# A change to a kernel

A Trainium2 kernel in raw Bass. Each change is traced through the code before it is run; then its result is given, and at the end why.

## The inputs

From the reference program:

~~~python
kernel_name = 'mk_macaron_d1_jaxref_r8_1eaaf5'
_drawn_inputs = setup_inputs
def setup_inputs(seed: int=0):
    np.random.seed(seed)
    _w = jnp.asarray
    def _L0_attn_setup():
        import jax, jax.numpy as jnp
        import numpy as np
        key = jax.random.key(seed)
        ks = jax.random.split(key, 5)
        Bsz, T, d = (8, 256, 128)
        x = jax.random.normal(ks[0], (Bsz, T, d), dtype=jnp.float32)
        W_in = jax.random.normal(ks[1], (d, d), dtype=jnp.float32) * (1.0 / np.sqrt(d))
        b_in = jnp.zeros((d,), dtype=jnp.float32)
        log_A = -jnp.ones((d,), dtype=jnp.float32)
        B_vec = jax.random.normal(ks[2], (d,), dtype=jnp.float32) * 0.05
        C = jax.random.normal(ks[3], (d, d), dtype=jnp.float32) * 0.05
        D = jnp.zeros((d,), dtype=jnp.float32)
        return {'x': x, 'W_in': W_in, 'b_in': b_in, 'log_A': log_A, 'B_vec': B_vec, 'C': C, 'D': D}
    _L0_attn_in = _L0_attn_setup()
    def _L0_ffn_setup():
        import jax, jax.numpy as jnp
        import numpy as np
        NUM_EXPERTS = 8
        EXPERT_CAPACITY = 2.0
        key = jax.random.key(seed)
        k1, k2, k3, k4 = jax.random.split(key, 4)
        B, T, C, H, E = (4, 512, 128, 512, NUM_EXPERTS)
        x = jax.random.normal(k1, (B, T, C), jnp.float32)
        gate_w = jax.random.normal(k2, (C, E), jnp.float32) * 0.02
        w1 = jax.random.normal(k3, (E, C, H), jnp.float32) * 0.02
        w2 = jax.random.normal(k4, (E, H, C), jnp.float32) * 0.02
        return {'x': x, 'gate_w': gate_w, 'w1': w1, 'w2': w2}
    _L0_ffn_in = _L0_ffn_setup()
    _d = {'L0_attn_x': _L0_attn_in['x'], 'L0_attn_W_in': _L0_attn_in['W_in'], 'L0_attn_b_in': _L0_attn_in['b_in'], 'L0_attn_log_A': _L0_attn_in['log_A'], 'L0_attn_B_vec': _L0_attn_in['B_vec'], 'L0_attn_C': _L0_attn_in['C'], 'L0_attn_D': _L0_attn_in['D'], 'L0_ffn_gate_w': _L0_ffn_in['gate_w'], 'L0_ffn_w1': _L0_ffn_in['w1'], 'L0_ffn_w2': _L0_ffn_in['w2']}
    _x0 = _d['L0_attn_x']
    _d['L0_attn_x'] = jax.random.normal(jax.random.fold_in(jax.random.key(seed), 1), (16, 256, 128), dtype=_x0.dtype)
    del _x0
    return _d
def setup_inputs(seed=0):
    import zlib
    import numpy as np
    out = dict(_drawn_inputs(seed))
    spreads = {'L0_attn_b_in': (0.0, 2.0), 'L0_attn_log_A': (-1.0, 0.6), 'L0_attn_D': (0.0, 0.1)}
    factors = {'L0_ffn_gate_w': 5.288, 'L0_ffn_w1': 4.719, 'L0_ffn_w2': 4.641}
    for name, (base, spread) in spreads.items():
        noise = np.random.default_rng([zlib.crc32(name.encode()), seed]).standard_normal(out[name].shape)
        drawn = base * np.exp(spread * noise) if base else spread * noise
        out[name] = jnp.asarray(drawn.astype(out[name].dtype))
    for name, factor in factors.items():
        out[name] = (out[name] * factor).astype(out[name].dtype)
    return out
~~~

## The kernel

This version passes the check below. Parts that the changes do not touch are left out, as marked.

~~~python
import numpy as np
from contextlib import ExitStack, contextmanager
import concourse.bass as bass
from concourse import mybir
FP32 = mybir.dt.float32
FP16 = mybir.dt.float16
INT32 = mybir.dt.int32
UINT32 = mybir.dt.uint32
ALU = mybir.AluOpType
ACT = mybir.ActivationFunctionType
AX = mybir.AxisListType
RED = bass.bass_isa.ReduceOp
class Chain:
    def __init__(self, eng, sem):
        self.eng, self.sem = eng, sem
        self.base, self.local, self.offset = 0, 0, 0
    def counted(self, instruction):
        instruction.then_inc(self.sem, 1)
        self.local += 1
    def hold(self):
        self.eng.wait_ge(self.sem, self.offset + self.base + self.local)
    def link(self, instruction):
        self.counted(instruction)
        self.hold()
    @contextmanager
    def loop(self, start, end, links):
        self.base, self.local = self.base + self.local, 0
        with self.eng.Fori(start, end) as i:
            self.offset = i * links
            self.base -= start * links
            yield i
            assert self.local == links, (self.local, links)
            self.base += start * links
        self.base, self.local, self.offset = self.base + (end - start) * links, 0, 0
def macaron_kernel(nc, x_d, w_in_d, b_in_d, log_a_d, b_vec_d, c_d, d_d, gate_d, w1_d, w2_d, out_d):
    B, T, C = x_d.shape
    E, _, H = w1_d.shape
    P = 128
    TH = T // P
    CAP = 2 * T // E
    HB = B // 2
    NPH = 4
    NCH = 4
    CB = HB // NCH
    CT = CB * TH
    HT = HB * TH
    PAIRS = E // 2
    HC = H // P
    UNITS = 2 * PAIRS * 2
    SLOTS = HB * CAP
    ROUNDS = CAP // 8
    assert C == P and SLOTS == 512 and 2 * CAP == P and HC == 4 and NCH == PAIRS
    EPS = 1e-5
    LN_SCALE = 2.0 ** 10
    GATE_TOP = 2.0 ** 13
    W_TOP = 2.0 ** 15
    H_SCALE = 2.0 ** -4
    Y_SCALE = 2.0 ** -15
    H_CREDIT = 4
    O_CREDIT = 4
    EXP_BITS = 0x7F800000
# ... lines 62 to 64 left out
    with ctx:
        def sb(name, shape, dt=FP32):
            return ctx.enter_context(nc.sbuf_tensor(name, shape, dt))
        def sem(name):
            return ctx.enter_context(nc.semaphore(name))
        x = sb("x", [P, B * TH, C])
        w1f = sb("w1f", [P, E, H])
        w2f = sb("w2f", [P, E, HC, C])
        hf = w1f[:, :, :].rearrange("p e h -> p (e h)").rearrange("p (u s) -> p u s", u=4)
        w1s = sb("w1s", [P, 2, E, H], FP16)
        w2s = sb("w2s", [P, 2, E, HC, C], FP16)
# ... lines 76 to 91 left out
        amax_all = sb("amax_all", [P, 4])
        pow2 = sb("pow2", [P, 4])
        scale = sb("scale", [P, 4])
# ... lines 95 to 123 left out
        RW = HB * E
# ... lines 125 to 142 left out
        ps = ctx.enter_context(nc.psum_tensor("ps", [P, 8, 512], FP32))
        Y_BANK, TY_BANK, SIDE_BANK, SCORE_BANK = 4, 5, 6, 7
        FINAL_BANKS = [0, 1, 2, 3, SIDE_BANK, SCORE_BANK, 0, 1]
# ... lines 146 to 154 left out
        w_shared, w_scaled = sem("w_shared"), sem("w_scaled")
        w_high, w1_split, w2_split = sem("w_high"), sem("w1_split"), sem("w2_split")
        gate_high, gate_split = sem("gate_high"), sem("gate_split")
        loga_exp = sem("loga_exp")
        dve_chain, act_chain, pool_chain = sem("dve_chain"), sem("act_chain"), sem("pool_chain")
# ... lines 160 to 175 left out
        CREDIT = 2
        def tiles_of(half, i):
            return bass.ds(half * HT + i * CT, CT) if not isinstance(i, int) else slice(half * HT + i * CT, half * HT + (i + 1) * CT)
        def at(i, n):
            return bass.ds(i, n) if not isinstance(i, int) else slice(i, i + n)
        def att_part(part):
            return slice(0, CT) if part == 0 else slice(CT, HT)
        block = ctx.enter_context(nc.Block())
        @block.sync
        def _(sp):
# ... lines 186 to 189 left out
            for k in range(NCH):
                sp.dma_start(x[:, k * CT:(k + 1) * CT, :], xv[:, k * CT:(k + 1) * CT, :]).then_inc(x_in[k], 16)
            sp.dma_start(w1f[:, :, :], w1_d.rearrange("e c h -> c e h")).then_inc(w1_in, 16)
            sp.dma_start(w2f[:, :, :, :], w2_d.rearrange("e (k p) c -> p e k c", p=P)).then_inc(w2_in, 16)
            sp.dma_start(x[:, HT:2 * HT, :], xv[:, HT:2 * HT, :]).then_inc(x_in[NCH], 16)
            sp.dma_start(w_in[:, :], w_in_d).then_inc(att_in, 16)
# ... lines 196 to 206 left out
            sp.wait_ge(out_sent, (2 + NCH) * 16)
        @block.gpsimd
        def _(pool):
            chain = Chain(pool, pool_chain)
            chain.link(nc.gpsimd.memset(ident[:, :], 0.0))
            chain.link(nc.gpsimd.affine_select(out=ident[:, :], in_=ident[:, :], compare_op=ALU.not_equal,
                                               fill=1.0, base=0, pattern=[[-1, P]], channel_multiplier=1))
            nc.gpsimd.tensor_copy(ident16[:, :], ident[:, :]).then_inc(consts, 1)
            nc.gpsimd.memset(half_neg[:, :], -0.5).then_inc(consts, 1)
            nc.gpsimd.iota(iota[:, :], pattern=[[1, T]], base=0, channel_multiplier=0,
                           allow_small_or_imprecise_dtypes=True).then_inc(consts, 1)
            pool.wait_ge(consts, 3)
            def ffn_rstd(c, k=0):
                pool.wait_ge(ln_var, c + 1)
                nc.gpsimd.tensor_tensor(rstd[:, k, :], var_eps[:, k, :], half_neg[:, 0:CT], ALU.pow).then_inc(ln_rstd, 1)
            def att_rstd_pool(p, part):
                pool.wait_ge(att_var, (p - 1) * 2 + part + 1)
                t = att_part(part)
                nc.gpsimd.tensor_tensor(rstd_a[:, t], var_eps_a[:, t], half_neg[:, t], ALU.pow).then_inc(att_rstd, 1)
            def att_skip(a, half, i):
                pool.wait_ge(z_ready, a + 1)
                if not (isinstance(a, int) and a == 0):
                    pool.wait_ge(xd_added, a)
                tiles = tiles_of(half, i)
                chain.link(nc.gpsimd.tensor_tensor(zd[:, :, :], za[:, :, :],
                                                   d_row[:, :].unsqueeze(1).broadcast_to([P, CT, C]), ALU.mult))
                nc.gpsimd.tensor_tensor(x[:, tiles, :], x[:, tiles, :], zd[:, :, :], ALU.add).then_inc(xd_added, 1)
            def xn_part(c, i, z=zf):
                pool.wait_ge(xn_high, c + 1)
                hi, lo = (xn[:, part, at(i * CT, CT), :] for part in range(2))
                nc.gpsimd.tensor_tensor(lo, z[:, :, :], hi, ALU.subtract).then_inc(xn_ready, 1)
            def y_low(p, i):
                for g in range(2):
                    pool.wait_ge(y_high, (p * PAIRS + i) * 2 + g + 1)
                    hi, lo = (ys[:, part, 4 * g:4 * g + 4, at(i, 1), :] for part in range(2))
                    nc.gpsimd.tensor_tensor(lo, yf[:, g, :, :].unsqueeze(2), hi, ALU.subtract).then_inc(y_split, 1)
            def x_update(p, b, k):
                pool.wait_ge(o_copied, O_CREDIT + p * HB + b + 1)
                xs = x[:, at((p % 2) * HT + b * TH, TH), :]
                nc.gpsimd.tensor_tensor(xs, xs, xo[:, k, :, :], ALU.add).then_inc(x_updated, 1)
            pool.nop().then_inc(y_split, CREDIT)
            pool.nop().then_inc(x_updated, O_CREDIT)
            pool.wait_ge(gate_max, 1)
            nc.gpsimd.partition_all_reduce(amax_all[:, 2:3], amax[:, 2:3], P, RED.max).then_inc(gate_shared, 1)
            for i in range(NCH):
                ffn_rstd(i, i)
                if i >= 1:
                    xn_part(i - 1, i - 1, za if i % 2 == 0 else zf)
            xn_part(NCH - 1, NCH - 1, za)
            for k, squares in enumerate((w1_squares, w2_squares)):
                pool.wait_ge(squares, 1)
                nc.gpsimd.partition_all_reduce(amax_all[:, k:k + 1], amax[:, k:k + 1], P, RED.add).then_inc(w_shared, 1)
            pool.wait_ge(w_high, 1)
            nc.gpsimd.tensor_tensor(w1s[:, 1, :, :], w1f[:, :, :], w1s[:, 0, :, :], ALU.subtract).then_inc(w1_split, 1)
            pool.wait_ge(w_high, 2)
            nc.gpsimd.tensor_tensor(w2s[:, 1, :, :, :], w2f[:, :, :, :], w2s[:, 0, :, :, :], ALU.subtract).then_inc(w2_split, 1)
            for p in range(NPH):
                half, nxt = p - 1, (p + 1) * NCH
                with_att, with_ffn = p in (1, 2), p < NPH - 1
                if with_att:
                    att_rstd_pool(p, 0)
                    att_skip(half * NCH, half, 0)
                    att_rstd_pool(p, 1)
                if with_ffn:
                    ffn_rstd(nxt)
                with pool.Fori(0, PAIRS - 1) if not with_att else chain.loop(0, PAIRS - 1, 1) as i:
                    if with_ffn:
                        xn_part(nxt + i, i)
                    if with_att:
                        att_skip(half * NCH + i + 1, half, i + 1)
                    if with_ffn:
                        ffn_rstd(nxt + i + 1)
                    y_low(p, i)
                if with_ffn:
                    y_low(p, PAIRS - 1)
                    for b in range(HB):
                        x_update(p, b, b % O_CREDIT)
        @block.scalar
        def _(act):
            chain = Chain(act, act_chain)
            def tables(function):
                nc.scalar.activation(act_spare[:, :], half_neg[:, 0:1], function)
            def xt_copy(c, k=0):
                act.wait_ge(xt_ready, c + 1)
                nc.scalar.copy(xt[:, k, :, :, :], xt_banks[k]).then_inc(xt_copied, 1)
            def zt_copy(a):
                act.wait_ge(zt_ready, a + 1)
                nc.scalar.copy(zt[:, :], side).then_inc(zt_copied, 1)
            def bt_make(a):
                act.wait_ge(u_ready, a + 1)
                if not (isinstance(a, int) and a == 0):
                    act.wait_ge(hseq_ready, a)
                nc.scalar.activation(bt[:, :], side, ACT.Identity, bias=b_times_b[:, :],
                                     scale=b_vec[:, :]).then_inc(bt_ready, 1)
            def softmax_exp(ph):
                act.wait_ge(sdiff_ready, ph + 1)
                nc.scalar.activation(sexp[:, :, :], sdiff[:, :, :], ACT.Exp, scale=exp_scale[:, :]).then_inc(sexp_ready, 1)
            def turned_copy(p, b, k):
                act.wait_ge(turned, p * HB + b + 1)
                if not (p == 0 and isinstance(b, int) and b < 2):
                    act.wait_ge(gathered, p * HB + b - 1)
                nc.scalar.copy(onehot_t[:, k, :, :].rearrange("p h s -> p (h s)"),
                               ps[:, Y_BANK + k, :].bitcast(FP16)).then_inc(turned_copied, 1)
            def high_copy(p, b, k):
                act.wait_ge(gathered, p * HB + b + 1)
                nc.scalar.copy(xin[:, 0, :, at(b, 1), :],
                               ps[:, 2 * k, :].rearrange("p (e o s) -> p e o s", e=E, o=1)).then_inc(high_copied, 1)
            def gelu(p, i, u):
                n = p * UNITS + i * 4 + u
                act.wait_ge(up_done, n + 1)
                act.wait_ge(h_low, n + 1)
                nc.scalar.activation(hf[:, u, :], ps[:, 2 * (u % 2):2 * (u % 2) + 2, :].rearrange("p a b -> p (a b)"),
                                     ACT.Gelu, scale=gelu_scale[:, :]).then_inc(gelu_done, 1)
            def high(p, i, u):
                n = p * UNITS + i * 4 + u
                if u in act_high[p]:
                    act.wait_ge(gelu_done, CREDIT + n + 1)
                    nc.scalar.activation(hs[:, u, 0, :], hf[:, u, :], ACT.Copy, scale=h_scale[:, :]).then_inc(h_high, 1)
            def y_high_copy(p, i):
                for g in range(2):
                    act.wait_ge(y_weighed, CREDIT + (p * PAIRS + i) * 2 + g + 1)
                    nc.scalar.copy(ys[:, 0, 4 * g:4 * g + 4, at(i, 1), :], yf[:, g, :, :].unsqueeze(2)).then_inc(y_high, 1)
            def y_copy(p, i, k):
                act.wait_ge(down_done, p * E + i * 2 + k + 1)
                nc.scalar.copy(yt[:, :, k, :], ps[:, Y_BANK, :].rearrange("p (b s) -> p b s", b=HB)).then_inc(y_copied, 1)
            def o_copy(p, b, k):
                act.wait_ge(scattered, p * HB + b + 1)
                act.wait_ge(x_updated, p * HB + b + 1)
                nc.scalar.activation(xo[:, k, :, :], ps[:, k, 0:TH * C].rearrange("p (h c) -> p h c", h=TH), ACT.Copy,
                                     scale=out_scale[:, :]).then_inc(o_copied, 1)
            act.nop().then_inc(o_copied, O_CREDIT)
            act.nop().then_inc(high_copied, CREDIT)
            act.nop().then_inc(gelu_done, CREDIT)
            act.nop().then_inc(y_copied, 1)
            act.wait_ge(gate_scaled, 1)
            nc.scalar.activation(gws[:, 0, :], gwf[:, :], ACT.Copy, scale=scale[:, 2:3]).then_inc(gate_high, 1)
            junk = hs[:, :, :, :].rearrange("p u a s -> p (u a s)")[:, 0:E * H]
            xt_copy(0)
            act.wait_ge(w1_in, 16)
            nc.scalar.activation(junk, w1f[:, :, :].rearrange("p e h -> p (e h)"), ACT.Square,
                                 accum_out=amax[:, 0:1]).then_inc(w1_squares, 1)
            for i in range(1, NCH):
                if i >= 2:
                    act.wait_ge(scored, i - 1)
                xt_copy(i, i % 2)
            softmax_exp(0)
            act.wait_ge(att_in, 6 * 16)
            nc.scalar.activation(exp_a[:, :], log_a[:, :], ACT.Exp).then_inc(loga_exp, 1)
            for k, (wf, ws) in enumerate(((w1f[:, :, :], w1s[:, 0, :, :]), (w2f[:, :, :, :], w2s[:, 0, :, :, :]))):
                act.wait_ge(w_scaled, k + 1)
                chain.link(nc.scalar.activation(wf, wf, ACT.Copy, scale=scale[:, k:k + 1]))
                nc.scalar.copy(ws, wf).then_inc(w_high, 1)
            for p in range(NPH):
                turned_copy(p, 0, 0)
                turned_copy(p, 1, 1)
                with act.Fori(0, HB // 2 - 1) as i:
                    high_copy(p, 2 * i, 0)
                    turned_copy(p, 2 * i + 2, 0)
                    high_copy(p, 2 * i + 1, 1)
                    turned_copy(p, 2 * i + 3, 1)
                high_copy(p, HB - 2, 0)
                high_copy(p, HB - 1, 1)
                att, nxt = (p - 1) * NCH, (p + 1) * NCH
                with_att, with_ffn = p in (1, 2), p < NPH - 1
                gelu(p, 0, 0)
                if with_att:
                    zt_copy(att)
                high(p, 0, 0)
                gelu(p, 0, 1)
                if with_att:
                    bt_make(att)
                high(p, 0, 1)
                for u in range(2, 4):
                    gelu(p, 0, u)
                    high(p, 0, u)
                with act.Fori(0, PAIRS - 1) as i:
                    gelu(p, i + 1, 0)
                    y_copy(p, i, 0)
# ... lines 385 to 411 left out
        def _(dve):
            chain = Chain(dve, dve_chain)
            link = chain.link
            def carry():
                nc.vector.tensor_scalar(carrier[:, :], half_neg[:, 0:1], 1.0, None, ALU.mult)
            def statistics(tile, st):
                for t in range(st.shape[1]):
                    last = nc.vector.bn_stats(st[:, t, :], x[:, tile + t, :])
                link(last)
            def variance(st, m, ve, ready, scale=1.0):
                for t in range(st.shape[1]):
                    last = nc.vector.bn_aggr(m[:, t, :], st[:, t, :])
                link(last)
                nc.vector.tensor_scalar(ve, m[:, :, 1], EPS, scale, ALU.add, ALU.mult).then_inc(ready, 1)
            def normalise(half, i, m, r, z, first=0):
                for t in range(CT):
                    last = nc.vector.tensor_scalar(z[:, t, :], x[:, half * HT + i * CT + t, :], m[:, at(first + t, 1), 0],
                                                   r[:, at(first + t, 1)], ALU.subtract, ALU.mult)
                return last
            def ffn_stats(half, i, k=0):
                statistics(half * HT + i * CT, stats[:, k])
            def ffn_var(k=0):
                variance(stats[:, k], mv[:, k], var_eps[:, k, :], ln_var, LN_SCALE ** -2)
            def ffn_norm(c, half, i, k=0, z=zf, p=0):
                dve.wait_ge(ln_rstd, c + 1)
                if not isinstance(c, int):
                    dve.wait_ge(xn_ready, NCH + p * (NCH - 1) + i)
                elif c >= NCH:
                    dve.wait_ge(xn_ready, NCH + (p + 1) * (NCH - 1))
                elif c >= 2:
                    dve.wait_ge(xn_ready, c - 1)
                link(normalise(half, i, mv[:, k], rstd[:, k, :], z))
                nc.vector.tensor_copy(xn[:, 0, at(i * CT, CT), :], z[:, :, :]).then_inc(xn_high, 1)
            def xn_low(p, i):
                dve.wait_ge(xn_high, (p + 2) * NCH)
                hi, lo = (xn[:, part, i * CT:(i + 1) * CT, :] for part in range(2))
                nc.vector.tensor_tensor(lo, zf[:, :, :], hi, ALU.subtract).then_inc(xn_last, 1)
                dve.wait_ge(xn_last, p + 1)
            def att_stats(half, part):
                t = att_part(part)
                statistics(half * HT + t.start, stats_a[:, t])
                variance(stats_a[:, t], mv_a[:, t], var_eps_a[:, t], att_var)
            def att_norm(a, half, i):
                if isinstance(i, int):
                    dve.wait_ge(att_rstd, half * 2 + 1)
                else:
                    dve.wait_ge(att_rstd, half * 2 + 2)
                if not (isinstance(a, int) and a == 0):
                    dve.wait_ge(xd_added, a)
                    dve.wait_ge(zt_ready, a)
                normalise(half, i, mv_a, rstd_a, za, i * CT).then_inc(z_ready, 1)
            def scan_constants():
                dve.wait_ge(loga_exp, 1)
                link(nc.vector.memset(decay[:, :], -1.0))
                nc.vector.tensor_scalar(b_times_b[:, :], b_in[:, :], b_vec[:, :], None, ALU.mult)
                link(nc.vector.tensor_scalar(decay[:, :], decay[:, :], exp_a[:, :], None, ALU.mult))
            def att_scan(a):
                dve.wait_ge(bt_ready, a + 1)
                for b in range(CB):
                    rows = slice(b * T, (b + 1) * T)
                    last = nc.vector.tensor_tensor_scan(hseq[:, rows], decay[:, :], bt[:, rows], 0.0, ALU.mult, ALU.add)
                last.then_inc(hseq_ready, 1)
            def att_add(a, half, i):
                dve.wait_ge(v_ready, a + 1)
                dve.wait_ge(xd_added, a + 1)
                xs = x[:, tiles_of(half, i), :]
                nc.vector.tensor_tensor(xs, side.rearrange("p (t c) -> p t c", t=CT), xs, ALU.add).then_inc(v_added, 1)
            def softmax_diff(ph):
                dve.wait_ge(scored, (ph + 1) * NCH)
                sc = score.rearrange("p h b e -> p (h b) e")
                link(nc.vector.tensor_reduce(smax[:, :], sc, AX.X, ALU.max))
                nc.vector.tensor_tensor(sdiff[:, :, :], sc, smax[:, :].unsqueeze(2).broadcast_to([P, HT, E]),
                                        ALU.subtract).then_inc(sdiff_ready, 1)
            def softmax_probs(ph):
                dve.wait_ge(sexp_ready, ph + 1)
                link(nc.vector.tensor_reduce(ssum[:, :], sexp[:, :, :], AX.X, ALU.add))
                link(nc.vector.reciprocal(srec[:, :], ssum[:, :]))
                nc.vector.tensor_tensor(probs[:, :, :], sexp[:, :, :], srec[:, :].unsqueeze(2).broadcast_to([P, HT, E]),
                                        ALU.mult).then_inc(probs_ready, 1)
            def topk(ph, meanwhile={}):
                dve.wait_ge(pt_turned, ph + 1)
                link(nc.vector.tensor_copy(ranked[:, :], side[:, 0:P]))
                def keep(r, h):
                    rows, cols = slice(h * RW, (h + 1) * RW), slice(8 * r, 8 * r + 8)
                    places = cols if h == 0 else slice(CAP - 8 * r - 8, CAP - 8 * r)
                    back = slice(None, None, 1 - 2 * h)
                    nc.vector.tensor_scalar(idx2[rows, :, places][:, :, back], idx[rows, cols].unsqueeze(1).broadcast_to([RW, 2, 8]),
                                            float(h * P), None, ALU.add)
                    return nc.vector.tensor_scalar(top2[rows, :, places][:, :, back],
                                                   top[rows, cols].unsqueeze(1).broadcast_to([RW, 2, 8]), 1.0, None, ALU.mult)
                for r in range(ROUNDS):
                    best = top[:, 8 * r:8 * r + 8]
                    chain.counted(nc.vector.max(best, ranked[:, :]))
                    if r > 0:
                        keep(r - 1, 0)
                    chain.hold()
                    found = nc.vector.max_index(idx[:, 8 * r:8 * r + 8], best, ranked[:, :])
                    if r in meanwhile:
                        meanwhile[r]()
                    if r < ROUNDS - 1:
                        found = nc.vector.match_replace(ranked[:, :], best, ranked[:, :], -1.0)
                    chain.counted(found)
                    if r > 0:
                        keep(r - 1, 1)
                    chain.hold()
                keep(ROUNDS - 1, 0)
                keep(ROUNDS - 1, 1).then_inc(topk_ready, 1)
                dve.wait_ge(topk_turned, ph + 1)
                idx_a, top_a = side[:, 0:RW], side[:, 2 * RW:3 * RW]
                link(nc.vector.tensor_copy(second[:, :, :], side.rearrange("p (k h r) -> p k h r", k=4, h=2)[:, 0:2, 1, :]))
                idx_b, top_b = second[:, 0, :], second[:, 1, :]
                nc.vector.tensor_tensor(first_wins[:, :], top_a, top_b, ALU.is_ge)
                link(nc.vector.tensor_tensor(idx_diff[:, :], idx_a, idx_b, ALU.subtract))
                chain.counted(nc.vector.tensor_tensor(idx_diff[:, :], idx_diff[:, :], first_wins[:, :], ALU.mult))
                def of_parity(m, par):
                    rows = slice(par * CAP, (par + 1) * CAP)
                    return m[rows, :].rearrange("p (b q o) -> p o q b", q=PAIRS, o=2)[:, par, :, :]
                for par in range(2):
                    nc.vector.tensor_tensor(top_s2[par * CAP:(par + 1) * CAP, :, :], of_parity(top_a, par), of_parity(top_b, par), ALU.max)
                chain.hold()
                for par in range(2):
                    last = nc.vector.tensor_tensor(idx_s[par * CAP:(par + 1) * CAP, :, :], of_parity(idx_b, par),
                                                   of_parity(idx_diff, par), ALU.add)
                link(last)
                nc.vector.tensor_scalar(top_s[:, :, :], top_s2[:, :, :], Y_SCALE, None, ALU.mult)
            def build(p, b):
                for q in range(PAIRS):
                    last = nc.vector.tensor_scalar(onehot[:, at(b, 1), q, :], iota[:, :].unsqueeze(1),
                                                   idx_s[:, q, at(b, 1)], None, ALU.is_equal)
                last.then_inc(onehot_ready, 1)
            def low_copy(p, b, k):
                dve.wait_ge(gathered, p * HB + b + 1)
                nc.vector.tensor_scalar(xin[:, 1, :, at(b, 1), :],
                                        ps[:, 2 * k + 1, :].rearrange("p (e o s) -> p e o s", e=E, o=1),
                                        1.0, None, ALU.mult).then_inc(low_copied, 1)
            def h_parts(p, i, u):
                n = p * UNITS + i * 4 + u
                if u not in act_high[p]:
                    dve.wait_ge(gelu_done, CREDIT + n + 1)
                    link(nc.vector.tensor_scalar(hs[:, u, 0, :], hf[:, u, :], h_scale[:, :], None, ALU.mult))
                else:
                    dve.wait_ge(h_high, highs[p] + i * len(act_high[p]) + act_high[p].index(u) + 1)
                nc.vector.scalar_tensor_tensor(hs[:, u, 1, :], hf[:, u, :], h_scale[:, :], hs[:, u, 0, :],
                                               ALU.mult, ALU.subtract).then_inc(h_low, 1)
            def y_weigh(p, i, g, bank=TY_BANK):
                n = (p * PAIRS + i) * 2 + g
                dve.wait_ge(y_turned, n + 1)
                dve.wait_ge(y_split, n + 1)
                nc.vector.tensor_tensor(yf[:, g, :, :], ps[:, bank, :].rearrange("p (b c) -> p b c", b=4),
                                        top_s[:, at(i, 1), 4 * g:4 * g + 4].rearrange("p o b -> p (o b)").unsqueeze(2).broadcast_to([P, 4, C]),
                                        ALU.mult).then_inc(y_weighed, 1)
            def y_low_final(p, g):
                dve.wait_ge(y_high, (p * PAIRS + PAIRS - 1) * 2 + g + 1)
                hi, lo = (ys[:, part, 4 * g:4 * g + 4, PAIRS - 1, :] for part in range(2))
                nc.vector.tensor_tensor(lo, yf[:, g, :, :], hi, ALU.subtract).then_inc(y_final, 1)
            def x_update_final(p, b):
                dve.wait_ge(scattered, p * HB + b + 1)
                xs = x[:, (p % 2) * HT + b * TH:(p % 2) * HT + (b + 1) * TH, :]
                nc.vector.scalar_tensor_tensor(xs, ps[:, FINAL_BANKS[b], 0:TH * C].rearrange("p (h c) -> p h c", h=TH),
                                               out_scale[:, :], xs, ALU.mult, ALU.add).then_inc(x_final, 1)
            dve.nop().then_inc(low_copied, CREDIT)
            dve.nop().then_inc(h_low, H_CREDIT)
            dve.nop().then_inc(y_weighed, CREDIT)
            def pow2_scale(cols):
                link(nc.vector.tensor_scalar(pow2[:, cols].bitcast(INT32), amax_all[:, cols].bitcast(INT32),
                                             EXP_BITS, None, ALU.bitwise_and))
                link(nc.vector.tensor_scalar(pow2[:, cols], pow2[:, cols], 2.0 ** -60, None, ALU.max))
                link(nc.vector.reciprocal(scale[:, cols], pow2[:, cols]))
                link(nc.vector.tensor_scalar(scale[:, cols], scale[:, cols], GATE_TOP, None, ALU.mult))
            dve.wait_ge(gate_in, 16)
            nc.vector.tensor_reduce(amax[:, 2:3], gwf[:, :], AX.X, ALU.max, apply_absolute_value=True).then_inc(gate_max, 1)
            dve.wait_ge(gate_shared, 1)
            pow2_scale(slice(2, 3))
            nc.vector.tensor_scalar(exp_scale[:, :], pow2[:, 2:3], 1.0 / (GATE_TOP * LN_SCALE), None, ALU.mult).then_inc(gate_scaled, 1)
            def weight_scale(k):
                dve.wait_ge(w_shared, k + 1)
                w, pw, sc = amax_all[:, k:k + 1], pow2[:, k:k + 1], scale[:, k:k + 1]
                link(nc.vector.tensor_scalar(w, w, 2.0 ** -100, 2.0 ** 100, ALU.max, ALU.min))
                link(nc.vector.tensor_scalar(pw.bitcast(INT32), w.bitcast(INT32), 1, EXP_BITS,
                                             ALU.logical_shift_right, ALU.bitwise_and))
                link(nc.vector.tensor_scalar(pw, pw, 2.0 ** 64, None, ALU.mult))
                link(nc.vector.reciprocal(sc, pw))
                link(nc.vector.tensor_scalar(sc, sc, W_TOP, None, ALU.mult))
                if k == 0:
                    nc.vector.tensor_scalar(h_scale[:, :], sc, H_SCALE, None, ALU.mult)
                    nc.vector.tensor_scalar(gelu_scale[:, :], pw, 1.0 / (W_TOP * LN_SCALE), None, ALU.mult).then_inc(w_scaled, 1)
                else:
                    link(nc.vector.tensor_scalar(out_scale[:, :], pow2[:, 0:1], pw, None, ALU.mult))
                    nc.vector.tensor_scalar(out_scale[:, :], out_scale[:, :], 0.5 / (W_TOP * W_TOP * H_SCALE * Y_SCALE),
                                            None, ALU.mult).then_inc(w_scaled, 1)
            def w2_square_sum():
                dve.wait_ge(w2_gram, 1)
                link(nc.vector.tensor_tensor(hseq[:, 0:C], gram, ident[:, :], ALU.mult))
                nc.vector.tensor_reduce(amax[:, 1:2], hseq[:, 0:C], AX.X, ALU.add).then_inc(w2_squares, 1)
            def first_norm(i):
                ffn_norm(i, 0, i, i, za if i % 2 else zf)
            for i in range(NCH):
                dve.wait_ge(x_in[i], 16)
                ffn_stats(0, i, i)
                ffn_var(i)
                if i == 1:
                    dve.wait_ge(gate_high, 1)
                    nc.vector.scalar_tensor_tensor(gws[:, 1, :], gwf[:, :], scale[:, 2:3], gws[:, 0, :],
                                                   ALU.mult, ALU.subtract).then_inc(gate_split, 1)
                if i >= 1:
                    first_norm(i - 1)
            first_norm(NCH - 1)
            weight_scale(0)
            softmax_diff(0)
            softmax_probs(0)
            topk(0, {3: w2_square_sum, 4: lambda: weight_scale(1)})
            dve.wait_ge(x_in[NCH], 16)
            for p in range(NPH):
                for b in range(HB // 2):
                    build(p, b)
                with dve.Fori(0, HB // 4) as i:
                    low_copy(p, 2 * i, 0)
                    build(p, 2 * i + HB // 2)
                    low_copy(p, 2 * i + 1, 1)
                    build(p, 2 * i + 1 + HB // 2)
                low_copy(p, HB // 2, 0)
                low_copy(p, HB // 2 + 1, 1)
                half, other, nxt = p - 1, (p + 1) % 2, (p + 1) * NCH
                att = half * NCH
                with_att, with_ffn = p in (1, 2), p < NPH - 1
                if p == 0:
                    scan_constants()
                if with_att:
                    att_stats(half, 0)
                low_copy(p, HB - 2, 0)
                if with_att:
                    low_copy(p, HB - 1, 1)
                    att_norm(att, half, 0)
                else:
                    low_copy(p, HB - 1, 1)
                if with_att:
                    att_stats(half, 1)
                h_parts(p, 0, 0)
                if with_att:
                    att_scan(att)
                h_parts(p, 0, 1)
                if with_att:
                    att_add(att, half, 0)
                    dve.wait_ge(v_added, att + 1)
                if with_ffn:
                    ffn_stats(other, 0)
                    ffn_var()
                h_parts(p, 0, 2)
                with chain.loop(0, PAIRS - 1, (4 - len(act_high[p])) + 3 * with_ffn) as i:
                    if with_att:
                        att_norm(att + i + 1, half, i + 1)
                    h_parts(p, i, 3)
                    if with_ffn:
                        ffn_norm(nxt + i, other, i, p=p)
                    h_parts(p, i + 1, 0)
                    if with_att:
                        att_scan(att + i + 1)
                    h_parts(p, i + 1, 1)
                    if with_att:
                        att_add(att + i + 1, half, i + 1)
                        dve.wait_ge(v_added, att + i + 2)
                        carry()
                    if with_ffn:
                        ffn_stats(other, i + 1)
                        carry()
                        ffn_var()
                    h_parts(p, i + 1, 2)
                    y_weigh(p, i, 0)
                    y_weigh(p, i, 1, SIDE_BANK)
                if with_ffn:
                    ffn_norm(nxt + NCH - 1, other, NCH - 1, p=p)
                    xn_low(p, NCH - 1)
                h_parts(p, PAIRS - 1, 3)
                if with_ffn:
                    softmax_diff(p + 1)
                if with_ffn:
                    softmax_probs(p + 1)
                    topk(p + 1, {0: lambda: y_weigh(p, PAIRS - 1, 0), 1: lambda: y_weigh(p, PAIRS - 1, 1, Y_BANK)})
                else:
                    y_weigh(p, PAIRS - 1, 0)
# ... lines 692 to 699 left out
        def _(pe):
            def att_turn(a):
                pe.wait_ge(z_ready, a + 1)
                for t in range(CT):
                    last = nc.tensor.transpose(side[:, t * P:(t + 1) * P], za[:, t, :], ident[:, :])
                last.then_inc(zt_ready, 1)
            def att_in_proj(a):
                pe.wait_ge(zt_copied, a + 1)
                nc.tensor.matmul(side, w_in[:, :], zt[:, :], start=True, stop=True).then_inc(u_ready, 1)
            def att_out_proj(a):
                pe.wait_ge(hseq_ready, a + 1)
                for t in range(CT):
                    last = nc.tensor.matmul(side[:, t * P:(t + 1) * P], hseq[:, t * P:(t + 1) * P], c_mat[:, :],
                                            start=True, stop=True)
                last.then_inc(v_ready, 1)
            def xn_turn(c, i, k=0, p=0):
                if isinstance(i, int) and c >= NCH:
                    pe.wait_ge(xn_last, c // NCH)
                elif isinstance(i, int):
                    pe.wait_ge(xn_ready, c + 1)
                else:
                    pe.wait_ge(xn_ready, NCH + p * (NCH - 1) + i + 1)
                if not (isinstance(c, int) and c < NCH):
                    pe.wait_ge(y_weighed, CREDIT + 2 * (c - NCH))
                for t in range(CT):
                    for part in range(2):
                        last = nc.tensor.transpose(xt_banks[k][:, t, part, :], xn[:, part, i * CT + t, :], ident16[:, :])
                last.then_inc(xt_ready, 1)
            def scores(c, i, buf=0):
                pe.wait_ge(xt_copied, c + 1)
                for t in range(CT):
                    dst = score[:, t % TH, i * CB + t // TH, :]
                    for k, (a, b) in enumerate(((0, 0), (0, 1), (1, 0))):
                        last = nc.tensor.matmul(dst, xt[:, buf, t, a, :], gws[:, b, :], start=(k == 0), stop=(k == 2))
                last.then_inc(scored, 1)
            def turn_probs(ph):
                pe.wait_ge(probs_ready, ph + 1)
                nc.tensor.transpose(side[:, 0:P], probs[:, :, :].rearrange("p t e -> p (t e)"), ident[:, :]).then_inc(pt_turned, 1)
            def turn_topk(ph):
                pe.wait_ge(topk_ready, ph + 1)
                for k, m in enumerate((idx2, top2)):
                    last = nc.tensor.transpose(side[:, k * P:(k + 1) * P], m[:, :, :].rearrange("r a s -> r (a s)"), ident[:, :])
                last.then_inc(topk_turned, 1)
            def turn_onehot(p, b, k):
                pe.wait_ge(onehot_ready, p * HB + b + 1)
                dst = ps[:, Y_BANK + k, :].bitcast(FP16).rearrange("p (h q s) -> p h q s", h=TH, q=PAIRS)
                for h in range(TH):
                    for q in range(PAIRS):
                        last = nc.tensor.transpose(dst[:, h, q, :], onehot[:, b, q, h * P:(h + 1) * P], ident16[:, :])
                last.then_inc(turned, 1)
            def gather(p, b, k):
                pe.wait_ge(turned_copied, p * HB + b + 1)
                pe.wait_ge(high_copied, p * HB + b + 1)
                pe.wait_ge(low_copied, p * HB + b + 1)
                for part in range(2):
                    for h in range(TH):
                        last = nc.tensor.matmul(ps[:, 2 * k + part, :], xn[:, part, b * TH + h, :], onehot_t[:, k, h, :],
                                                start=(h == 0), stop=(h == TH - 1))
                last.then_inc(gathered, 1)
            def up(p, i, u):
                n = p * UNITS + i * 4 + u
                pe.wait_ge(gelu_done, n + 1)
                e = i * 2 + u // 2
                for j in range(2):
                    cols = slice((2 * (u % 2) + j) * P, (2 * (u % 2) + j + 1) * P)
                    for k, (a, b) in enumerate(((0, 0), (0, 1), (1, 0))):
                        last = nc.tensor.matmul(ps[:, 2 * (u % 2) + j, :], w1s[:, a, e, cols],
                                                xin[:, b, e, :, :].rearrange("p b s -> p (b s)"),
                                                start=(k == 0), stop=(k == 2))
                last.then_inc(up_done, 1)
            def down(p, i, u):
                n = p * UNITS + i * 4 + u
                e = i * 2 + u // 2
                pe.wait_ge(h_low, H_CREDIT + n + 1)
                if u % 2 == 0:
                    pe.wait_ge(y_copied, p * E + e + 1)
                for j in range(2):
                    for k, (a, b) in enumerate(((0, 0), (1, 0), (0, 1))):
                        last = nc.tensor.matmul(ps[:, Y_BANK, :], w2s[:, a, e, 2 * (u % 2) + j, :],
                                                hs[:, u, b, j * SLOTS:(j + 1) * SLOTS],
                                                start=(u % 2 == 0 and j == 0 and k == 0), stop=(u % 2 == 1 and j == 1 and k == 2))
                if u % 2 == 1:
                    last.then_inc(down_done, 1)
            def turn_y(p, i, g, bank=TY_BANK):
                n = (p * PAIRS + i) * 2 + g
                pe.wait_ge(y_copied, 1 + p * E + i * 2 + 2)
                if bank != Y_BANK:
                    pe.wait_ge(y_weighed, n + 1)
                for b in range(4):
                    last = nc.tensor.transpose(ps[:, bank, b * P:(b + 1) * P], yt[:, 4 * g + b, :, :].rearrange("p a s -> p (a s)"), ident[:, :])
                last.then_inc(y_turned, 1)
            def scatter(p, b, k, pairs):
                if 0 in pairs and p < NPH - 1:
                    pe.wait_ge(o_copied, p * HB + b + 1)
                for h in range(TH):
                    for q in pairs:
                        for part in range(2):
                            last = nc.tensor.matmul(ps[:, k, h * C:(h + 1) * C], onehot[:, b, q, h * P:(h + 1) * P],
                                                    ys[:, part, b, q, :], start=(h == 0 and q == 0 and part == 0),
                                                    stop=(h == TH - 1 and q == PAIRS - 1 and part == 1))
                if PAIRS - 1 in pairs:
                    last.then_inc(scattered, 1)
            pe.wait_ge(consts, 3)
            pe.wait_ge(gate_split, 1)
            for i in range(NCH):
                if i >= 2:
                    scores(i - 2, i - 2, i % 2)
                xn_turn(i, i, i % 2)
            for i in range(NCH - 2, NCH):
                scores(i, i, i % 2)
            pe.wait_ge(w2_in, 16)
            for e in range(E):
                if e == 1:
                    turn_probs(0)
                for k in range(HC):
                    last = nc.tensor.matmul(gram, w2f[:, e, k, :], w2f[:, e, k, :], start=(e == 0 and k == 0),
                                            stop=(e == E - 1 and k == HC - 1))
            last.then_inc(w2_gram, 1)
            turn_topk(0)
            for p in range(NPH):
                turn_onehot(p, 0, 0)
                with pe.Fori(0, HB // 2 - 1) as i:
                    turn_onehot(p, 2 * i + 1, 1)
                    gather(p, 2 * i, 0)
                    turn_onehot(p, 2 * i + 2, 0)
                    gather(p, 2 * i + 1, 1)
                turn_onehot(p, HB - 1, 1)
                gather(p, HB - 2, 0)
                gather(p, HB - 1, 1)
                att, nxt = (p - 1) * NCH, (p + 1) * NCH
                with_att, with_ffn = p in (1, 2), p < NPH - 1
                pe.wait_ge(high_copied, CREDIT + (p + 1) * HB)
                pe.wait_ge(low_copied, CREDIT + (p + 1) * HB)
                pe.wait_ge(w1_split, 1)
                up(p, 0, 0)
                if with_att:
                    pe.wait_ge(att_in, 6 * 16)
                    att_turn(att)
                up(p, 0, 1)
                if with_att:
                    att_in_proj(att)
                up(p, 0, 2)
                up(p, 0, 3)
                if with_att:
                    att_out_proj(att)
                pe.wait_ge(w2_split, 1)
                down(p, 0, 0)
                with pe.Fori(0, PAIRS - 1) as i:
                    up(p, i + 1, 0)
                    down(p, i, 1)
                    if with_att:
                        pe.wait_ge(v_added, att + i + 1)
                        pe.wait_ge(y_weighed, CREDIT + (p * PAIRS + i) * 2)
                        att_turn(att + i + 1)
                    up(p, i + 1, 1)
                    if with_att:
                        att_in_proj(att + i + 1)
                    down(p, i, 2)
                    up(p, i + 1, 2)
                    if with_ffn:
                        xn_turn(nxt + i, i, p=p)
                    if with_att:
                        att_out_proj(att + i + 1)
                    down(p, i, 3)
                    up(p, i + 1, 3)
                    if with_ffn:
                        scores(nxt + i, i)
                    turn_y(p, i, 0)
                    if with_att:
                        pe.wait_ge(v_added, att + i + 2)
                    turn_y(p, i, 1, SIDE_BANK)
                    down(p, i + 1, 0)
                down(p, PAIRS - 1, 1)
                down(p, PAIRS - 1, 2)
                if with_ffn:
                    xn_turn(nxt + NCH - 1, NCH - 1)
                pe.wait_ge(y_split, CREDIT + p * PAIRS * 2 + 2 * (PAIRS - 1))
                for b in range(2):
                    scatter(p, b, b, range(PAIRS - 1))
                if with_ffn:
                    scores(nxt + NCH - 1, NCH - 1)
                down(p, PAIRS - 1, 3)
                scatter(p, 2, 2, range(PAIRS - 1))
                if with_ffn:
                    turn_probs(p + 1)
                turn_y(p, PAIRS - 1, 0)
                turn_y(p, PAIRS - 1, 1, Y_BANK)
                scatter(p, 3, 3, range(PAIRS - 1))
                if with_ffn:
                    pe.wait_ge(y_split, CREDIT + p * PAIRS * 2 + 2 * (PAIRS - 1) + 1)
                    for b in range(HB // 2):
                        scatter(p, b, b, range(PAIRS - 1, PAIRS))
                    pe.wait_ge(y_split, CREDIT + (p + 1) * PAIRS * 2)
# ... lines 893 to 905 left out
_INS = ['L0_attn_x', 'L0_attn_W_in', 'L0_attn_b_in', 'L0_attn_log_A', 'L0_attn_B_vec', 'L0_attn_C', 'L0_attn_D',
        'L0_ffn_gate_w', 'L0_ffn_w1', 'L0_ffn_w2']
def kernel(**inputs):
# ... lines 909 to 914 left out
    for name in _INS:
        a = _np.ascontiguousarray(inputs[name])
        arrays[f"in_{name}_dram"] = a
        args.append(nc.dram_tensor(f"in_{name}_dram", a.shape, _mybir.dt.from_np(a.dtype), kind="ExternalInput").ap())
    shape = inputs['L0_attn_x'].shape
    out = nc.dram_tensor("out_dram", shape, _mybir.dt.float32, kind="ExternalOutput").ap()
# ... lines 921 to 924 left out
~~~

## The check

Each version is built for the chip and then run in the instruction-level simulator with its race detector on. The run must end, and the outputs must be finite and agree with the reference within bounds. A version can fail by a data race, a semaphore race, a deadlock, NaN or inf, wrong values, a read of memory that it has not written, or a refusal by the build. The simulator fills memory that was never written with NaN and refuses most reads of bytes that still belong to an earlier tile.

## Change 1, to the kernel above

~~~diff
--- before.py
+++ after.py
@@ -258,8 +258,6 @@
                 nc.gpsimd.partition_all_reduce(amax_all[:, k:k + 1], amax[:, k:k + 1], P, RED.add).then_inc(w_shared, 1)
             pool.wait_ge(w_high, 1)
             nc.gpsimd.tensor_tensor(w1s[:, 1, :, :], w1f[:, :, :], w1s[:, 0, :, :], ALU.subtract).then_inc(w1_split, 1)
-            pool.wait_ge(w_high, 2)
-            nc.gpsimd.tensor_tensor(w2s[:, 1, :, :, :], w2f[:, :, :, :], w2s[:, 0, :, :, :], ALU.subtract).then_inc(w2_split, 1)
             for p in range(NPH):
                 half, nxt = p - 1, (p + 1) * NCH
                 with_att, with_ffn = p in (1, 2), p < NPH - 1
@@ -352,10 +350,11 @@
             softmax_exp(0)
             act.wait_ge(att_in, 6 * 16)
             nc.scalar.activation(exp_a[:, :], log_a[:, :], ACT.Exp).then_inc(loga_exp, 1)
-            for k, (wf, ws) in enumerate(((w1f[:, :, :], w1s[:, 0, :, :]), (w2f[:, :, :, :], w2s[:, 0, :, :, :]))):
-                act.wait_ge(w_scaled, k + 1)
-                chain.link(nc.scalar.activation(wf, wf, ACT.Copy, scale=scale[:, k:k + 1]))
-                nc.scalar.copy(ws, wf).then_inc(w_high, 1)
+            act.wait_ge(w_scaled, 1)
+            chain.link(nc.scalar.activation(w1f[:, :, :], w1f[:, :, :], ACT.Copy, scale=scale[:, 0:1]))
+            nc.scalar.copy(w1s[:, 0, :, :], w1f[:, :, :]).then_inc(w_high, 1)
+            act.wait_ge(w_scaled, 2)
+            nc.scalar.activation(w2s[:, 0, :, :, :], w2f[:, :, :, :], ACT.Copy, scale=scale[:, 1:2]).then_inc(w_high, 1)
             for p in range(NPH):
                 turned_copy(p, 0, 0)
                 turned_copy(p, 1, 1)
@@ -460,6 +459,11 @@
                     dve.wait_ge(xd_added, a)
                     dve.wait_ge(zt_ready, a)
                 normalise(half, i, mv_a, rstd_a, za, i * CT).then_inc(z_ready, 1)
+            def w2_low(i):
+                dve.wait_ge(w_high, 2)
+                pair = at(2 * i, 2)
+                nc.vector.scalar_tensor_tensor(w2s[:, 1, pair, :, :], w2f[:, pair, :, :], scale[:, 1:2], w2s[:, 0, pair, :, :],
+                                               ALU.mult, ALU.subtract).then_inc(w2_split, 1)
             def scan_constants():
                 dve.wait_ge(loga_exp, 1)
                 link(nc.vector.memset(decay[:, :], -1.0))
@@ -619,7 +623,7 @@
             weight_scale(0)
             softmax_diff(0)
             softmax_probs(0)
-            topk(0, {3: w2_square_sum, 4: lambda: weight_scale(1)})
+            topk(0, {6: w2_square_sum, 7: lambda: weight_scale(1)})
             dve.wait_ge(x_in[NCH], 16)
             for p in range(NPH):
                 for b in range(HB // 2):
@@ -636,6 +640,7 @@
                 with_att, with_ffn = p in (1, 2), p < NPH - 1
                 if p == 0:
                     scan_constants()
+                    w2_low(0)
                 if with_att:
                     att_stats(half, 0)
                 low_copy(p, HB - 2, 0)
@@ -661,6 +666,8 @@
                     if with_att:
                         att_norm(att + i + 1, half, i + 1)
                     h_parts(p, i, 3)
+                    if p == 0:
+                        w2_low(i + 1)
                     if with_ffn:
                         ffn_norm(nxt + i, other, i, p=p)
                     h_parts(p, i + 1, 0)
@@ -805,11 +812,12 @@
                 if i >= 2:
                     scores(i - 2, i - 2, i % 2)
                 xn_turn(i, i, i % 2)
-            for i in range(NCH - 2, NCH):
-                scores(i, i, i % 2)
+            scores(NCH - 2, NCH - 2, 0)
             pe.wait_ge(w2_in, 16)
             for e in range(E):
                 if e == 1:
+                    scores(NCH - 1, NCH - 1, 1)
+                if e == 2:
                     turn_probs(0)
                 for k in range(HC):
                     last = nc.tensor.matmul(gram, w2f[:, e, k, :], w2f[:, e, k, :], start=(e == 0 and k == 0),
@@ -842,7 +850,8 @@
                 up(p, 0, 3)
                 if with_att:
                     att_out_proj(att)
-                pe.wait_ge(w2_split, 1)
+                if p == 0:
+                    pe.wait_ge(w2_split, 1)
                 down(p, 0, 0)
                 with pe.Fori(0, PAIRS - 1) as i:
                     up(p, i + 1, 0)
@@ -868,6 +877,8 @@
                     if with_att:
                         pe.wait_ge(v_added, att + i + 2)
                     turn_y(p, i, 1, SIDE_BANK)
+                    if p == 0:
+                        pe.wait_ge(w2_split, i + 2)
                     down(p, i + 1, 0)
                 down(p, PAIRS - 1, 1)
                 down(p, PAIRS - 1, 2)
~~~

### Trace

**Step 1, the hunks in order.**
- Pool: drops `pool.wait_ge(w_high, 2)` and the w2 low-part subtract with its `w2_split` increment.
- Act: the two-trip weight loop is unrolled. w1 is unchanged. w2 is no longer scaled in place: one activation writes `w2s[:, 0]` from raw `w2f` with `scale[:, 1:2]`.
- DVE: new `w2_low(i)` on two experts at a time, touching `w2f`, `scale`, `w2s[:, 0]`, `w2s[:, 1]`, `w_high` and `w2_split`.
- DVE: the `topk(0, ...)` callbacks move from rounds 3 and 4 to rounds 6 and 7.
- DVE: `w2_low(0)` comes after `scan_constants()`, and `w2_low(i + 1)` goes into the loop of phase 0.
- PE: `scores(NCH - 1, ...)` moves to before e=1 of the gram, and `turn_probs(0)` to before e=2.
- PE: the `w2_split` wait becomes phase 0 only, with `i + 2` in the loop.

**Step 2, Pool's removal.** The removed wait guarded only the removed subtract. The next Pool work, `ffn_rstd(nxt)`, waits `ln_var` itself. The w1 subtract still waits `w_high` 1. No later Pool instruction reads w2.

**Step 3, Act's w2 line.** Are `w2f` and `scale[:, 1:2]` ready? `act.wait_ge(w_scaled, 2)` follows the last instruction of `weight_scale(1)`, which follows `w_shared` 2, `w2_squares` and `w2_gram`; PE waited `w2_in` 16 before the gram. The fp32 SBUF input, fp16 SBUF output and [P,1] scale are ordinary ScalarE operands. Whether `scale` itself holds the right value depends on the links inside `weight_scale(1)`, taken up in step 6.

**Step 4, `w2_low` and its counts.** `dve.wait_ge(w_high, 2)` puts it after the Act write. Operands: fp32 `w2f` pair [128,2,4,128], a [128,1] scalar, fp16 `w2s` high, fp16 output, all in SBUF and starting at partition 0, so no quadrant mismatch. Nothing printed but its load writes `w2f` any more. The layout lines 76 to 91 are left out, so any alias there is unseen.

Counts: `w2_low(0)` covers experts 0 and 1 and makes `w2_split` 1. Loop trips i=0,1,2 cover experts 2-3, 4-5, 6-7 and give 2, 3, 4. PE waits 1 before `down(0,0,0)` (e=0), then 2, 3, 4 before `down(0,i+1,0)` for i=0,1,2, with e=2,4,6. The counts match. Later phases need no wait, since PE has already passed value 4. The function adds no chain count, so the loop's `assert self.local == links` is unaffected.

Could it deadlock? In trip i the DVE reaches `w2_low(i + 1)` after `h_parts(p, i, 3)`, which needs only gelu of unit 3; PE issues `up(p, i, 3)` before its `w2_split` wait. Act reaches the w2 activation before any `turned_copy`. There is no cycle.

**Step 5, the PE move.** `gram` and `xt_banks` are defined in left-out lines. The first gram matmuls now follow `xt_copied` 3 rather than 4. If gram shared a bank with buffer 1 of xt, or with the scores, this would matter, but the printed lines do not decide it. `softmax_diff(0)` still gets `scored` 4 before `turn_probs(0)` is needed, so the order e=1 then e=2 causes no wait cycle.

**Step 6, the callback rounds.** CAP = 2*256/8 = 64 and ROUNDS = 8, so r runs 0 to 7 and both callbacks fire.

Round 6: `chain.counted(max)`, `keep(5, 0)`, hold, `max_index`, then `w2_square_sum` with its `link`, then `found = nc.vector.match_replace(...)`, since 6 < 7. `chain.counted(found)` is applied to an instruction issued after the callback. The counts are in program order, so the callback's hold means its own multiply.

Round 7: does `found` still come after the callback? The code runs
`found = nc.vector.max_index(...)`,
`if r in meanwhile: meanwhile[r]()`,
`if r < ROUNDS - 1:` which is false at r=7,
`chain.counted(found)`.
So `found` is the `max_index` issued before `weight_scale(1)`, and its increment is attached to it only after the whole callback has been written. In the old version, rounds 3 and 4 always replaced `found` with a later match_replace, and no other printed counted instruction has linked work after it.

**Step 7, semaphore values in round 7.** Let V be the chain total after the hold on `max`. In the DVE stream:
- `max_index`: raises `dve_chain` to V+1 on completion, though `local` has not counted it.
- `weight_scale(1)`, `link(clamp of w)`: `local` makes its target V+1. The clamp's own increment is really V+2. The hold `wait_ge(V+1)` is met by `max_index` alone.
- Next, the shift instruction reads `w.bitcast(INT32)`, the bytes of `amax_all[:, 1:2]` that the clamp writes. Nothing has waited for the clamp.
- Its link holds V+2, which the clamp meets, and the multiply by 2^64 reads and rewrites `pw` while the shift need not be complete.
- The reciprocal, the W_TOP multiply and the `out_scale` product and rescale follow with the same lag of one: each hold is met by the predecessor of the instruction it should cover.
- After the callback `counted(found)` brings the target to V+7, matching the seven increments, so the later hold is right and there is no hang.

Does queue order rescue this? The Trainium skill's Vector engine page says that the pipeline drain does not make a same-engine read-after-write safe, and that a [P,1] value used by the next instruction was read stale without a semaphore. These are exactly [P,1] dependent instructions, back to back, with no intervening instruction. `dve.wait_ge(w_shared, k + 1)` stands before the clamp and does not cover it. Nothing closes this suspicion.

**Step 8, class of the fault.** All increments of `dve_chain` come from one in-order engine, so this is not a matter of two engines meeting one wait. The unordered pair is memory: the clamp's write of `amax_all[:, 1:2]` against the shift's read, then `pow2`, `scale` and `out_scale`. Wrong or odd scales could follow, but the race is met earlier.

**Step 9, weighing.** The w2 split and its counts hold up. The gram move cannot be settled from the printed lines. The round 7 miscount is in the printed code on every schedule and comes once, before phase 0. The forecast is a data race on DVE inside `weight_scale(1)`, first on `amax_all[:, 1:2]`.

Verdict before the run: it fails with a data race (chance of passing: 5 in 100).

### Result

The version failed with a data race.

~~~text
RaceCondition: Single-core race (core 0)
READ(amax_all) without proper synchronization with prior op WRITE(amax_all) which is DVE instruction #128, but this READ is only synchronized with DVE instructions through #127.
Prior Instruction I-1417 : DVE TensorScalarPtr wait:S[w_shared]>=2 out=[dt.float32@amax_all_set+1:[[4, 128], [1, 1]]] in=[dt.float32@amax_all_set+1:[[4, 128], [1, 1]], 0.0000000000000000000000000000007888609052210118, 1267650600228229400000000000000] op0=AluOpType.max reverse0=False op1=AluOpType.min reverse1=False apply_transpose=False is_tensor_scalar_addr=False is_scalar_tensor_tensor=False is_tensor_tensor_scan=False negate_second_output=False  update:S[dve_chain]++1
Current Instruction I-1419 : DVE TensorScalarPtr wait:S[dve_chain]>=42 out=[dt.int32@pow2_set+1:[[4, 128], [1, 1]]] in=[dt.int32@amax_all_set+1:[[4, 128], [1, 1]], 1, 2139095040] op0=AluOpType.logical_shift_right reverse0=False op1=AluOpType.bitwise_and reverse1=False apply_transpose=False is_tensor_scalar_addr=False is_scalar_tensor_tensor=False is_tensor_tensor_scan=False negate_second_output=False  update:S[dve_chain]++1
~~~

## Trying a fix

Step 7 found it: I-1417 is the clamp writing `amax_all[:, 1:2]`; I-1419, the shift, waits only `dve_chain` 42, its V+1, supplied by `max_index`. The repair counts round 7's `max_index` before the callback, keeping both moved rounds; other printed delayed counts enclose no link.

~~~diff
--- before.py
+++ after.py
@@ -511,9 +511,10 @@
                     chain.hold()
                     found = nc.vector.max_index(idx[:, 8 * r:8 * r + 8], best, ranked[:, :])
+                    if r == ROUNDS - 1:
+                        chain.counted(found)
                     if r in meanwhile:
                         meanwhile[r]()
                     if r < ROUNDS - 1:
-                        found = nc.vector.match_replace(ranked[:, :], best, ranked[:, :], -1.0)
-                    chain.counted(found)
+                        chain.counted(nc.vector.match_replace(ranked[:, :], best, ranked[:, :], -1.0))
                     if r > 0:
                         keep(r - 1, 1)
~~~

In round 7 `local` now includes `max_index` before the clamp, so the clamp's hold asks for 43 and every later link covers its own instruction. Rounds 0 to 6 still count only `match_replace`, and each round's total is unchanged, so loops and later holds keep their values. The remaining risk is a hidden fault: the earlier gram start may meet a bank shared with `xt_banks`, or `w2f` may have an alias, both in left-out lines. The printed `w2_split` counts match. Chance of passing: 85 in 100.

The patched version passed the check.

The pass confirms that counting round 7's `max_index` before the callback cures the race under the check; the patched version was not run on a chip. Both moved rounds stay, no new wait is added, and nothing of the change is given up. The forecast's "Rounds 0 to 6 still count only `match_replace`" is false as written: each round also counts `max`. The doubts about `xt_banks` and `w2f` were guesses at left-out lines.

## Why change 1 failed

The deciding rule comes from the code and the message: a chain's count must advance in issue order, so that the value a `link` waits for includes the instruction it covers. Before the change, rounds 3 and 4 were protected because `found` was reassigned to a `match_replace` issued after the callback. The Vector engine page of the Trainium skill says that the drain does not make a same-engine read-after-write safe, so a chip is exposed too; that was not run.

The trace in hindsight. The trace's forecast was right, and steps 6 and 7 decided it: the six links and the one late increment recount to seven. The message confirms the pair named in step 8.

Step 7 gives the page's measurement as "a [P,1] value used by the next instruction", which is too wide: the measured [P,1] case is a per-partition scalar operand, whereas the shift reads `amax_all` as its tensor input. The page's general rule still covers it.

Step 5 rested on left-out definitions of `gram` and `xt_banks`. The patched version's pass, with the PE move kept, settles that doubt for the check, as it does the `w2_low` counts of step 4 and the unseen aliasing of `w2f`.

To carry over. When a callback with its own linked instructions runs between an instruction and its count, check that the increment attached afterwards goes to an instruction issued after the callback; an instruction issued before the callback must be counted before it. Take the last trip separately where a branch skips that instruction.
